# Causal masking of the diagonal block in the row-maximum pass of attention moved from TensorE to VectorE

A Trainium2 kernel in Tile, reviewed for correctness before it was run.

## The reference

~~~python
import numpy as np
import jax
import jax.numpy as jnp
def _softmax(x, axis=-1):
    return jax.nn.softmax(x, axis=axis)
def _gelu(x):
    return jax.nn.gelu(x, approximate=True)
def _silu(x):
    return jax.nn.silu(x)
def _sigmoid(x):
    return jax.nn.sigmoid(x)
def _layernorm(x, axis=-1, eps=1e-05):
    m = jnp.mean(x, axis=axis, keepdims=True)
    v = jnp.var(x, axis=axis, keepdims=True)
    return (x - m) / jnp.sqrt(v + eps)
def _scatter_add(tgt, idx, src, axis=0):
    return tgt.at[idx].add(src)
def _segment_sum(src, seg, n):
    return jax.ops.segment_sum(src, seg, n)
kernel_name = 'mk_seq_preln_d1_jaxref_r4_f66671'
def setup_inputs(seed: int=0):
    np.random.seed(seed)
    _w = jnp.asarray
    def _L0_attn_setup():
        import jax, jax.numpy as jnp
        import numpy as np
        import math
        N_HEAD = 16
        N_EMBD = 256
        HEAD_D = N_EMBD // N_HEAD
        BASE = 2500
        def rope(Y):
            d = Y.shape[-1]
            t = Y.shape[-2]
            theta = BASE ** (-2.0 * jnp.arange(d // 2, dtype=Y.dtype) / d)
            theta2 = jnp.concatenate([theta, theta], axis=0)
            pos = jnp.arange(1, t + 1, dtype=Y.dtype)
            C = pos[:, None] * theta2[None, :]
            cos, sin = (jnp.cos(C), jnp.sin(C))
            Y2 = jnp.concatenate([-Y[..., d // 2:], Y[..., :d // 2]], axis=-1)
            return Y * cos + Y2 * sin
        key = jax.random.key(seed)
        ks = jax.random.split(key, 9)
        s = 0.02
        x = jax.random.normal(ks[0], (4, 512, N_EMBD), dtype=jnp.float32)
        Wq = jax.random.normal(ks[1], (N_EMBD, N_EMBD), dtype=jnp.float32) * s
        bq = jnp.zeros((N_EMBD,), dtype=jnp.float32)
        Wk = jax.random.normal(ks[2], (N_EMBD, N_EMBD), dtype=jnp.float32) * s
        bk = jnp.zeros((N_EMBD,), dtype=jnp.float32)
        Wv = jax.random.normal(ks[3], (N_EMBD, N_EMBD), dtype=jnp.float32) * s
        bv = jnp.zeros((N_EMBD,), dtype=jnp.float32)
        Wo = jax.random.normal(ks[4], (N_EMBD, N_EMBD), dtype=jnp.float32) * s
        bo = jnp.zeros((N_EMBD,), dtype=jnp.float32)
        return {'x': x, 'Wq': Wq, 'bq': bq, 'Wk': Wk, 'bk': bk, 'Wv': Wv, 'bv': bv, 'Wo': Wo, 'bo': bo}
    _L0_attn_in = _L0_attn_setup()
    def _L0_ffn_setup():
        import jax, jax.numpy as jnp
        import numpy as np
        BLOCK = 16
        _GRID = jnp.array([0.0, 0.5, 1.0, 1.5, 2.0, 3.0, 4.0, 6.0], dtype=jnp.float32)
        _MID = jnp.array([0.25, 0.75, 1.25, 1.75, 2.5, 3.5, 5.0], dtype=jnp.float32)
        def fp4_quant_dequant(x):
            shape = x.shape
            xb = x.reshape(shape[:-1] + (shape[-1] // BLOCK, BLOCK))
            scale = jnp.max(jnp.abs(xb), axis=-1, keepdims=True) / 6.0
            scale = jnp.maximum(scale, jnp.float32(1e-12))
            xn = xb / scale
            idx = jnp.searchsorted(_MID, jnp.abs(xn))
            q = _GRID[idx] * jnp.sign(xn) * scale
            return q.reshape(shape)
        def fp4_linear(x, w):
            xq = fp4_quant_dequant(x)
            wq = fp4_quant_dequant(w)
            return jnp.einsum('bsk,nk->bsn', xq, wq)
        key = jax.random.key(seed)
        k1, k2, k3, k4 = jax.random.split(key, 4)
        H, I = (256, 704)
        x = jax.random.normal(k1, (4, 1024, H), dtype=jnp.float32)
        w_gate = jax.random.normal(k2, (I, H), dtype=jnp.float32) * 0.02
        w_up = jax.random.normal(k3, (I, H), dtype=jnp.float32) * 0.02
        w_down = jax.random.normal(k4, (H, I), dtype=jnp.float32) * 0.02
        return {'x': x, 'w_gate': w_gate, 'w_up': w_up, 'w_down': w_down}
    _L0_ffn_in = _L0_ffn_setup()
    _d = {'L0_attn_x': _L0_attn_in['x'], 'L0_attn_Wq': _L0_attn_in['Wq'], 'L0_attn_bq': _L0_attn_in['bq'], 'L0_attn_Wk': _L0_attn_in['Wk'], 'L0_attn_bk': _L0_attn_in['bk'], 'L0_attn_Wv': _L0_attn_in['Wv'], 'L0_attn_bv': _L0_attn_in['bv'], 'L0_attn_Wo': _L0_attn_in['Wo'], 'L0_attn_bo': _L0_attn_in['bo'], 'L0_ffn_w_gate': _L0_ffn_in['w_gate'], 'L0_ffn_w_up': _L0_ffn_in['w_up'], 'L0_ffn_w_down': _L0_ffn_in['w_down']}
    _x0 = _d['L0_attn_x']
    _d['L0_attn_x'] = jax.random.normal(jax.random.fold_in(jax.random.key(seed), 1), (2, 2048, 256), dtype=_x0.dtype)
    del _x0
    return _d
def reference(L0_attn_x, L0_attn_Wq, L0_attn_bq, L0_attn_Wk, L0_attn_bk, L0_attn_Wv, L0_attn_bv, L0_attn_Wo, L0_attn_bo, L0_ffn_w_gate, L0_ffn_w_up, L0_ffn_w_down):
    def _L0_attn_ref(x, Wq, bq, Wk, bk, Wv, bv, Wo, bo):
        import jax, jax.numpy as jnp
        import numpy as np
        import math
        N_HEAD = 16
        N_EMBD = 256
        HEAD_D = N_EMBD // N_HEAD
        BASE = 2500
        def rope(Y):
            d = Y.shape[-1]
            t = Y.shape[-2]
            theta = BASE ** (-2.0 * jnp.arange(d // 2, dtype=Y.dtype) / d)
            theta2 = jnp.concatenate([theta, theta], axis=0)
            pos = jnp.arange(1, t + 1, dtype=Y.dtype)
            C = pos[:, None] * theta2[None, :]
            cos, sin = (jnp.cos(C), jnp.sin(C))
            Y2 = jnp.concatenate([-Y[..., d // 2:], Y[..., :d // 2]], axis=-1)
            return Y * cos + Y2 * sin
        b, t, _ = x.shape
        def split_heads(y):
            return y.reshape(b, t, N_HEAD, HEAD_D).transpose(0, 2, 1, 3)
        q = split_heads(x @ Wq.T + bq)
        k = split_heads(x @ Wk.T + bk)
        v = split_heads(x @ Wv.T + bv)
        q, k = (rope(q), rope(k))
        scale = math.sqrt(HEAD_D)
        att = jnp.einsum('bhqd,bhkd->bhqk', q, k) / scale
        mask = jnp.tril(jnp.ones((t, t), dtype=bool))
        att = jnp.where(mask, att, -jnp.inf)
        att = jax.nn.softmax(att, axis=-1)
        y = jnp.einsum('bhqk,bhkd->bhqd', att, v)
        y = y.transpose(0, 2, 1, 3).reshape(b, t, N_EMBD)
        return y @ Wo.T + bo
    def _L0_ffn_ref(x, w_gate, w_up, w_down):
        import jax, jax.numpy as jnp
        import numpy as np
        BLOCK = 16
        _GRID = jnp.array([0.0, 0.5, 1.0, 1.5, 2.0, 3.0, 4.0, 6.0], dtype=jnp.float32)
        _MID = jnp.array([0.25, 0.75, 1.25, 1.75, 2.5, 3.5, 5.0], dtype=jnp.float32)
        def fp4_quant_dequant(x):
            shape = x.shape
            xb = x.reshape(shape[:-1] + (shape[-1] // BLOCK, BLOCK))
            scale = jnp.max(jnp.abs(xb), axis=-1, keepdims=True) / 6.0
            scale = jnp.maximum(scale, jnp.float32(1e-12))
            xn = xb / scale
            idx = jnp.searchsorted(_MID, jnp.abs(xn))
            q = _GRID[idx] * jnp.sign(xn) * scale
            return q.reshape(shape)
        def fp4_linear(x, w):
            xq = fp4_quant_dequant(x)
            wq = fp4_quant_dequant(w)
            return jnp.einsum('bsk,nk->bsn', xq, wq)
        gate = fp4_linear(x, w_gate)
        y = fp4_linear(x, w_up)
        h = jax.nn.silu(gate) * y
        return fp4_linear(h, w_down)
    x = L0_attn_x
    x = x + _L0_attn_ref(_layernorm(x, axis=-1), L0_attn_Wq, L0_attn_bq, L0_attn_Wk, L0_attn_bk, L0_attn_Wv, L0_attn_bv, L0_attn_Wo, L0_attn_bo)
    x = x + _L0_ffn_ref(_layernorm(x, axis=-1), L0_ffn_w_gate, L0_ffn_w_up, L0_ffn_w_down)
    return x
_drawn_inputs = setup_inputs
def setup_inputs(seed=0):
    import zlib
    import numpy as np
    out = dict(_drawn_inputs(seed))
    spreads = {'L0_attn_bq': (0.0, 0.8),
     'L0_attn_bk': (0.0, 0.8),
     'L0_attn_bv': (0.0, 0.3),
     'L0_attn_bo': (0.0, 0.1)}
    factors = {'L0_attn_Wq': 8.0, 'L0_attn_Wk': 8.0, 'L0_attn_Wv': 8.0}
    for name, (base, spread) in spreads.items():
        noise = np.random.default_rng([zlib.crc32(name.encode()), seed]).standard_normal(out[name].shape)
        drawn = base * np.exp(spread * noise) if base else spread * noise
        out[name] = jnp.asarray(drawn.astype(out[name].dtype))
    for name, factor in factors.items():
        out[name] = (out[name] * factor).astype(out[name].dtype)
    return out
~~~

## The kernel before

This version passed the check below.

~~~python
from contextlib import ExitStack
import concourse.bass as bass
import concourse.tile as tile
from concourse import mybir
from concourse._compat import with_exitstack
from concourse.masks import make_identity
F32 = mybir.dt.float32
F32R = mybir.dt.float32r
BF16 = mybir.dt.bfloat16
I32 = mybir.dt.int32
AF = mybir.ActivationFunctionType
ALU = mybir.AluOpType
AX = mybir.AxisListType
PSUM = bass.MemoryType.PSUM
P = 128
N_HEAD = 16
HD = 16
SLOT = 32
STRIP = 64
GROUP = 4
NG = N_HEAD // GROUP
NDUO = N_HEAD // 2
AUG = HD + 1
ROPE_BASE = 2500
LN_EPS = 1e-5
NEG = -1.0e30
CH = 512
TPC = CH // P
BLOCK = 16
ORDERED = (
    mybir.EngineType.PE,
    mybir.EngineType.DVE,
    mybir.EngineType.Activation,
    mybir.EngineType.Pool,
)
MAGIC = 1.5 * 2.0**22
EXPONENT = 0x7F800000
NUDGE = 1.0 - 1.5 * 2.0**-23
def merged(*lists):
    lists = [x for x in lists if x]
    done = [0] * len(lists)
    out = []
    while any(d < len(x) for d, x in zip(done, lists)):
        i = min(
            (i for i in range(len(lists)) if done[i] < len(lists[i])),
            key=lambda i: (done[i] + 0.5) / len(lists[i]),
        )
        out.append(lists[i][done[i]])
        done[i] += 1
    return out
@with_exitstack
def layer_kernel(
    ctx: ExitStack,
    tc: tile.TileContext,
    x: bass.AP,
    wq: bass.AP,
    bq: bass.AP,
    wk: bass.AP,
    bk: bass.AP,
    wv: bass.AP,
    bv: bass.AP,
    wo: bass.AP,
    bo: bass.AP,
    w_gate: bass.AP,
    w_up: bass.AP,
    w_down: bass.AP,
    rope: bass.AP,
    out: bass.AP,
):
    nc = tc.nc
    B, T, E = x.shape
    I = w_gate.shape[0]
    NT = T // P
    NC = T // CH
    KE = E // P
    KI = -(-I // P)
    IH = I // 2
    NBLK = E // P
    DUOS = NDUO // NBLK
    HEADS = N_HEAD // NBLK
    const = ctx.enter_context(tc.tile_pool(name="const", bufs=1))
    qry = ctx.enter_context(tc.tile_pool(name="qry", bufs=5))
    spill = ctx.enter_context(
        tc.tile_pool(name="spill", bufs=4, space=bass.MemoryType.DRAM)
    )
    att = ctx.enter_context(tc.tile_pool(name="att", bufs=2))
    exps = ctx.enter_context(tc.tile_pool(name="exps", bufs=4))
    pre = ctx.enter_context(tc.tile_pool(name="pre", bufs=1))
    ffn = ctx.enter_context(tc.tile_pool(name="ffn", bufs=2))
    ps_s = ctx.enter_context(tc.tile_pool(name="ps_s", bufs=3, space=PSUM))
    ps_a = ctx.enter_context(tc.tile_pool(name="ps_a", bufs=1, space=PSUM))
    ps_m = ctx.enter_context(tc.tile_pool(name="ps_m", bufs=1, space=PSUM))
    ident = const.tile([P, P], F32, name="ident")
    make_identity(nc, ident)
    def triangle(name, sign):
        full = pre.tile([P, 2, P], F32, tag="xnT", name="tri")
        nc.gpsimd.memset(full, 0.0)
        for strip in range(2):
            part = full[strip * STRIP : (strip + 1) * STRIP]
            nc.gpsimd.affine_select(
                out=part,
                in_=part,
                compare_op=ALU.is_ge,
                fill=NEG,
                base=0,
                pattern=[[-sign * STRIP, 2], [sign, P]],
                channel_multiplier=-sign,
            )
        t = const.tile([P, 2, P], BF16, name=name)
        nc.vector.tensor_copy(t, full)
        return t
    mask_q = triangle("mask_q", 1)
    mask_k = triangle("mask_k", -1)
    pick = const.tile([P, STRIP], BF16, name="pick")
    for strip in range(2):
        rows = slice(strip * STRIP, (strip + 1) * STRIP)
        nc.vector.tensor_copy(pick[rows], ident[rows, rows])
    less = []
    for d in range(2):
        flat = pre.tile([P, P], F32, tag="cs", name="flat")
        nc.gpsimd.memset(flat, 0.0)
        for h in range(2):
            r = STRIP * h + SLOT * d
            nc.gpsimd.memset(flat[r : r + SLOT], -1.0)
        t = const.tile([P, P], F32R, name=f"less{d}")
        nc.vector.tensor_copy(t, flat)
        less.append(t)
    minus_half = const.tile([P, 1], F32, name="minus_half")
    nc.gpsimd.memset(minus_half, -0.5)
    mslots = const.tile([P, TPC, GROUP, SLOT], F32, name="mslots")
    nc.gpsimd.memset(mslots, 0.0)
    bqk = const.tile([P, 2, 2, NBLK], F32, name="bqk")
    brows = pre.tile([4 * NBLK, P], F32, tag="xn", name="brows", bufs=3)
    for i, vec in enumerate((bq, bk)):
        plain = vec.rearrange("(n o) -> n o", n=NBLK)
        nc.scalar.dma_start(brows[i * NBLK : (i + 1) * NBLK], plain)
        rows = brows[(2 + i) * NBLK : (3 + i) * NBLK]
        for s in range(2):
            nc.scalar.dma_start(
                rows.rearrange("n (h s e) -> n h s e", s=2, e=HD // 2)[:, :, s],
                plain.rearrange("n (h s e) -> n h s e", s=2, e=HD // 2)[:, :, 1 - s],
            )
    bvb = const.tile([P, E], F32, name="bvb")
    bob = const.tile([P, E], F32, name="bob")
    nc.scalar.dma_start(bvb, bv.partition_broadcast(P))
    nc.scalar.dma_start(bob, bo.partition_broadcast(P))
    kTs, vs = {}, {}
    for c in range(NC):
        for blk in range(NBLK):
            kTs[c, blk] = const.tile([P, DUOS, CH], F32R, name=f"kT{c}_{blk}")
            v = const.tile([P, TPC * HEADS * AUG + HD], F32, name=f"v{c}_{blk}")
            vs[c, blk] = v
    wqkT = const.tile([P, KE, 2, 2, E], F32, name="wqkT")
    wvT = const.tile([P, KE, E], F32, name="wvT")
    woT = const.tile([P, KE, E], F32, name="woT")
    wgT = const.tile([P, KE, I], F32, name="wgT")
    wuT = const.tile([P, KE, I], F32, name="wuT")
    wdT = const.tile([P, KI, E], F32, name="wdT")
    def small(cols, name):
        return ps_m.tile([P, CH], F32, tag="pm", name=name)[:, :cols]
    last = {}
    seen = 0
    def in_order():
        nonlocal seen
        made = nc.cur_bb.bb.instructions
        new = []
        for ins in reversed(made):
            if len(new) == len(made) - seen:
                break
            new.append(ins)
        for ins in reversed(new):
            if ins.engine not in ORDERED:
                continue
            if ins.engine in last:
                tc.add_manual_dep(
                    ins,
                    last[ins.engine],
                    mybir.DependencyInfo(
                        mybir.DependencyClass.NoSync, mybir.DependencyReason.DATA
                    ),
                    reason="order of tracing",
                )
            last[ins.engine] = ins.name
        seen = len(made)
    def deviation(pool, src):
        stats = pool.tile([P, 6], F32, tag="stats", name="stats")
        mv = pool.tile([P, 2], F32, tag="mv", name="mv")
        ve = pool.tile([P, 1], F32, tag="ve", name="ve")
        rstd = pool.tile([P, 1], F32, tag="rstd", name="rstd")
        nc.vector.bn_stats(stats, src)
        nc.vector.bn_aggr(mv, stats)
        nc.gpsimd.tensor_scalar(ve, mv[:, 1:2], LN_EPS, 1.0, ALU.add, ALU.mult)
        nc.gpsimd.tensor_tensor(rstd, ve, minus_half, ALU.pow)
        return mv, rstd
    def normed(dst, src, mv, rstd):
        nc.vector.tensor_scalar(dst, src, mv[:, 0:1], rstd, ALU.subtract, ALU.mult)
    def fp4(src, engine=nc.gpsimd, step_of=None):
        r, n = src.shape
        nb = n // BLOCK
        def blocks(t):
            return t.rearrange("p (n k) -> p n k", k=BLOCK)
        def spread(t):
            return t.unsqueeze(2).to_broadcast([r, nb, BLOCK])
        scale = ffn.tile([P, nb], F32, tag=f"scale{n}", name="scale")[:r]
        def scaled():
            inv = ffn.tile([P, nb], F32, tag=f"inv{n}", name="inv")[:r]
            nc.vector.tensor_reduce(
                scale, blocks(src), AX.X, ALU.max, apply_absolute_value=True
            )
            nc.vector.tensor_scalar(scale, scale, 1.0 / 6.0, 1e-12, ALU.mult, ALU.max)
            nc.vector.reciprocal(inv, scale)
            nc.gpsimd.tensor_scalar(inv, inv, NUDGE, 1.0, ALU.mult, ALU.mult)
            engine.tensor_tensor(blocks(src), blocks(src), spread(inv), ALU.mult)
        def rounded():
            if step_of:
                step = step_of("step")[:r, :n]
            else:
                step = ffn.tile([P, I], F32, tag="step", name="step", bufs=1)[:r, :n]
            nc.vector.tensor_scalar(
                step.bitcast(I32), src.bitcast(I32), EXPONENT, None, ALU.bitwise_and
            )
            nc.vector.tensor_scalar(step, step, 1.0, MAGIC, ALU.max, ALU.mult)
            engine.tensor_tensor(src, src, step, ALU.add)
            engine.tensor_tensor(src, src, step, ALU.subtract)
            engine.tensor_tensor(blocks(src), blocks(src), spread(scale), ALU.mult)
        return scaled, rounded
    def load_plain(w, tag, pool=pre):
        raw = pool.tile([P, KE, E], F32, tag=tag, name="wraw")
        nc.sync.dma_start(raw, w.rearrange("(r p) i -> p r i", p=P))
        return raw
    def transpose_plain(raw, put):
        pt = small(KE * E, "ptw").rearrange("p (k r o) -> p k r o", k=KE, r=KE)
        for k in range(KE):
            for r in range(KE):
                nc.tensor.transpose(pt[:, k, r, :], raw[:, r, k * P : (k + 1) * P], ident)
        put(pt.rearrange("p k r o -> p k (r o)"))
    def put_exchanged(i):
        def put(pt):
            nc.scalar.copy(wqkT[:, :, i, 0, :], pt)
            for k in range(KE):
                dst = wqkT[:, k, i, 1, :].rearrange("p (h s e) -> p h s e", s=2, e=HD // 2)
                src = pt[:, k].rearrange("p (h s e) -> p h s e", s=2, e=HD // 2)
                for s in range(2):
                    nc.scalar.copy(dst[:, :, s], src[:, :, 1 - s])
        return put
    def load_rounded(w, row, rows, col, cols, put):
        st = {}
        def load():
            raw = ffn.tile([P, E], F32, tag="xn", name="wr", bufs=2)[:rows, :cols]
            nc.sync.dma_start(raw, w[row : row + rows, col : col + cols])
            st["raw"] = raw
            st["scaled"], st["rounded"] = fp4(raw)
        def turn():
            pt = small(KE * P, "ptr").rearrange("p (k o) -> p k o", k=KE)
            for k in range(0, cols, P):
                n = min(P, cols - k)
                nc.tensor.transpose(
                    pt[:n, k // P, :rows], st["raw"][:, k : k + n], ident[:rows, :rows]
                )
            put(pt)
        return [
            (0, load),
            (3, lambda: st["scaled"]()),
            (2, lambda: st["rounded"]()),
            (4, turn),
        ]
    def weight_items():
        items = []
        for w, wT in ((w_gate, wgT), (w_up, wuT)):
            for row in range(0, I, P):
                rows = min(P, I - row)
                def put(pt, wT=wT, row=row, rows=rows):
                    nc.scalar.copy(wT[:, :, row : row + rows], pt[:, :, :rows])
                items.append(load_rounded(w, row, rows, 0, E, put))
        for row in range(0, E, P):
            for col in range(0, I, E):
                cols = min(E, I - col)
                def put(pt, row=row, col=col, cols=cols):
                    for k in range(0, cols, P):
                        n = min(P, cols - k)
                        nc.scalar.copy(
                            wdT[:n, (col + k) // P, row : row + P], pt[:n, k // P, :]
                        )
                items.append(load_rounded(w_down, row, P, col, cols, put))
        return items
    xnTs, qTs = {}, {}
    def norm_steps(b, c):
        st = {}
        def load(i):
            t = c * TPC + i
            if i == 0:
                xnTs[b, c] = pre.tile([P, KE, CH], F32, tag="xnT", name="xnT")
            st[i] = pre.tile([P, E], F32, tag="xn", name="xin", bufs=3)
            nc.sync.dma_start(st[i], x[b, t * P : (t + 1) * P, :])
        def spread(i):
            st[i] = st[i], *deviation(pre, st[i])
        def norm(i):
            st[i], *by = st[i]
            normed(st[i], st[i], *by)
        def turn(i):
            pt = small(KE * P, "ptx").rearrange("p (k o) -> p k o", k=KE)
            for k in range(KE):
                nc.tensor.transpose(pt[:, k, :], st[i][:, k * P : (k + 1) * P], ident)
            nc.scalar.copy(xnTs[b, c][:, :, i * P : (i + 1) * P], pt)
        steps = []
        for i in range(TPC + 3):
            for what, lag in ((turn, 3), (norm, 2), (spread, 1), (load, 0)):
                if 0 <= i - lag < TPC:
                    steps.append((1, lambda what=what, at=i - lag: what(at)))
        return steps
    def project_steps(b, c, blk):
        cols = slice(blk * P, (blk + 1) * P)
        st = {}
        def begin():
            if b == 0:
                nc.gpsimd.memset(vs[c, blk], 1.0)
            st["cs"] = pre.tile([P, 2, CH], F32, tag="cs", name="cs")
            nc.sync.dma_start(
                st["cs"].rearrange("p s q -> p (s q)"),
                rope[:, c * 2 * CH : (c + 1) * 2 * CH],
            )
        def product(i):
            xnT = xnTs[b, c]
            pj = ps_s.tile([P, 2, CH], F32, tag="ps", name="pj")
            t1 = pre.tile([P, CH], F32, tag="t1", name="t1")
            t2 = pre.tile([P, CH], F32R, tag="t2", name="t2")
            for half in range(2):
                for k in range(KE):
                    nc.tensor.matmul(
                        pj[:, half, :],
                        lhsT=wqkT[:, k, i, half, cols],
                        rhs=xnT[:, k, :],
                        start=(k == 0),
                        stop=(k == KE - 1),
                    )
            for half in range(2):
                nc.vector.scalar_tensor_tensor(
                    (t1, t2.bitcast(F32))[half],
                    pj[:, half, :],
                    bqk[:, half, i, blk : blk + 1],
                    st["cs"][:, half, :],
                    ALU.add,
                    ALU.mult,
                )
            nc.gpsimd.tensor_tensor(t1, t1, t2.bitcast(F32), ALU.add)
            st["turned"] = t1, t2
        def laid_out(i):
            t1, t2 = st["turned"]
            high = pre.tile([P, CH], F32R, tag="high", name="high")
            nc.scalar.copy(high, t1)
            nc.gpsimd.tensor_tensor(t2, t1, high.bitcast(F32), ALU.subtract)
            parts = spill.tile([DUOS, 2, 2, HD, CH], F32, tag="parts", name="parts")
            for part, src in enumerate((high, t2)):
                nc.sync.dma_start(
                    parts[:, :, part].rearrange("d h e q -> (d h) e q"), src.bitcast(F32)
                )
            per = DUOS // 2
            if i == 0:
                for half in range(2):
                    qTs[b, c, 2 * blk + half] = qry.tile(
                        [P, per, CH], F32R, tag="qT", name="qT"
                    )
            for h in range(2):
                for half in range(2):
                    at = STRIP * h + SLOT * half
                    if i == 0:
                        for pair in range(2):
                            nc.sync.dma_start(
                                qTs[b, c, 2 * blk + pair][at : at + SLOT].bitcast(F32),
                                parts[per * pair : per * (pair + 1), h].rearrange(
                                    "d s e q -> (s e) d q"
                                ),
                            )
                    else:
                        src = parts[:, h, half].rearrange("d e q -> e d q")
                        for twice in range(2):
                            to = at + HD * twice
                            nc.sync.dma_start(
                                kTs[c, blk][to : to + HD].bitcast(F32), src
                            )
        def values():
            pv = small(CH, "pv").rearrange("p (i o) -> p i o", i=TPC)
            for i in range(TPC):
                for k in range(KE):
                    nc.tensor.matmul(
                        pv[:, i, :],
                        lhsT=xnTs[b, c][:, k, i * P : (i + 1) * P],
                        rhs=wvT[:, k, cols],
                        start=(k == 0),
                        stop=(k == KE - 1),
                    )
            nc.vector.tensor_tensor(
                vs[c, blk][:, : TPC * HEADS * AUG].rearrange(
                    "p (i h e) -> p i h e", i=TPC, e=AUG
                )[:, :, :, 1:],
                pv.rearrange("p i (h e) -> p i h e", e=HD),
                bvb[:, cols]
                .rearrange("p (h e) -> p h e", e=HD)
                .unsqueeze(1)
                .to_broadcast([P, TPC, HEADS, HD]),
                ALU.add,
            )
        return [
            (0, begin),
            (4, lambda: product(0)),
            (5, lambda: laid_out(0)),
            (4, lambda: product(1)),
            (5, lambda: laid_out(1)),
            (1, values),
        ]
    def strips(t, h, *rest):
        return t[(slice(STRIP * h, STRIP * (h + 1)), *rest)]
    def masked(sc, h, col, mask):
        for half in range(2):
            at = STRIP * half
            nc.tensor.matmul(
                sc[:, h, col + at : col + at + STRIP],
                lhsT=strips(mask, h, half),
                rhs=strips(pick, h),
                start=False,
                stop=(half == 1),
            )
    maxima = {}
    def max_steps(b, c, g):
        steps = []
        st = {}
        def one(i, kc, d):
            qT = qTs[b, c, g]
            kT = kTs[kc, g // 2]
            if "mx" not in st:
                st["mx"] = att.tile([P, TPC, 2, 2], F32, tag="mx", name="mx")
            if (kc, d) == (0, 0) and c:
                st["parts"] = att.tile([P, 2, 2, NC], F32, tag="parts", name="parts", bufs=3)
            duo = 2 * (g % 2) + d
            cols = CH if kc < c else (i + 1) * P
            sc = ps_s.tile([P, 2, CH], F32, tag="ps", name="sc")
            for h in range(2):
                nc.tensor.matmul(
                    sc[:, h, :cols],
                    lhsT=strips(qT, h, d, slice(i * P, (i + 1) * P)),
                    rhs=strips(kT, h, duo, slice(0, cols)),
                    start=True,
                    stop=(kc < c),
                )
            if kc == c:
                for h in range(2):
                    masked(sc, h, cols - P, mask_q)
            dst = st["mx"][:, i, :, d : d + 1] if c == 0 else st["parts"][:, :, d, kc : kc + 1]
            nc.vector.tensor_reduce(dst, sc[:, :, :cols], AX.X, ALU.max)
            if c and (kc, d) == (c, 1):
                nc.vector.tensor_reduce(
                    st["mx"][:, i].rearrange("p h d -> p (h d)"),
                    st["parts"][:, :, :, : c + 1].rearrange("p h d k -> p (h d) k"),
                    AX.X,
                    ALU.max,
                )
        def split():
            mx = st["mx"].rearrange("p i h d -> p i (h d)")
            nc.vector.tensor_copy(mslots[:, :, :, 0].bitcast(F32R), mx)
            nc.vector.tensor_tensor(mslots[:, :, :, 1], mx, mslots[:, :, :, 0], ALU.subtract)
        def turn():
            pt = small(CH, "ptm").rearrange("p (i q) -> p i q", i=TPC)
            for i in range(TPC):
                nc.tensor.transpose(
                    pt[:, i, :], mslots[:, i].rearrange("p s d -> p (s d)"), ident
                )
            mT = att.tile([P, CH], F32R, tag="mT", name="mT")
            nc.scalar.copy(mT, pt.rearrange("p i q -> p (i q)"))
            maxima[b, c, g] = mT
        for i in range(TPC):
            for kc in range(c + 1):
                for d in range(2):
                    steps.append(lambda i=i, kc=kc, d=d: one(i, kc, d))
        return steps, split, turn
    rows = {}
    def value_steps(b, c, g):
        nk = TPC * (c + 1)
        st = {}
        def offset(j):
            return max(0, j - TPC * c) * P
        def score(j, d):
            qT = qTs[b, c, g]
            kT = kTs[j // TPC, g // 2]
            mT = maxima[b, c, g]
            off = offset(j)
            duo = 2 * (g % 2) + d
            sc = ps_s.tile([P, 2, CH], F32, tag="ps", name="sx")
            ex = exps.tile([P, 2, CH], F32, tag="ex", name="ex")
            st[j, d] = ex
            jj = (j % TPC) * P
            for h in range(2):
                nc.tensor.matmul(
                    sc[:, h, off:],
                    lhsT=strips(kT, h, duo, slice(jj, jj + P)),
                    rhs=strips(qT, h, d, slice(off, CH)),
                    start=True,
                    stop=False,
                )
            for h in range(2):
                nc.tensor.matmul(
                    sc[:, h, off:],
                    lhsT=strips(less[d], h),
                    rhs=strips(mT, h, slice(off, CH)),
                    start=False,
                    stop=(j < TPC * c),
                )
            if j >= TPC * c:
                for h in range(2):
                    masked(sc, h, off, mask_k)
            nc.scalar.activation(ex[:, :, off:], sc[:, :, off:], AF.Exp, scale=HD**-0.5)
        def weigh(j):
            if j == 0:
                st["av"] = ps_a.tile([P, CH], F32, tag="av", name="av")
            v = vs[j // TPC, g // 2]
            off = offset(j)
            for d in range(2):
                for h in range(2):
                    s = 2 * d + h
                    at = ((j % TPC) * HEADS + GROUP * (g % 2) + s) * AUG
                    nc.tensor.matmul(
                        st["av"][SLOT * s : SLOT * (s + 1), off:],
                        lhsT=v[:, at : at + SLOT],
                        rhs=st[j, d][:, h, off:],
                        start=(j == 0),
                        stop=(j == nk - 1),
                    )
        def close():
            st["avs"] = att.tile([P, CH], F32, tag="avs", name="avs", bufs=1)
            nc.scalar.copy(st["avs"], st["av"])
        def divide():
            pt = small(CH, "pty").rearrange("p (i s d) -> p i s d", i=TPC, s=GROUP)
            for i in range(TPC):
                nc.tensor.transpose(
                    pt[:, i].rearrange("p s d -> p (s d)"),
                    st["avs"][:, i * P : (i + 1) * P],
                    ident,
                )
            den = att.tile([P, TPC, GROUP, 1], F32, tag="den", name="den")
            nc.vector.reciprocal(den, pt[:, :, :, 0:1])
            if g == 0:
                rows[b, c] = att.tile([P, TPC, E], F32, tag="y", name="y")
            wide = GROUP * HD
            nc.vector.tensor_tensor(
                rows[b, c][:, :, g * wide : (g + 1) * wide].rearrange(
                    "p i (s d) -> p i s d", d=HD
                ),
                pt[:, :, :, 1:AUG],
                den.to_broadcast([P, TPC, GROUP, HD]),
                ALU.mult,
            )
        steps = []
        for j in range(nk):
            for d in range(2):
                steps.append(lambda j=j, d=d: score(j, d))
            if j:
                steps.append(lambda j=j: weigh(j - 1))
        steps.append(lambda: weigh(nk - 1))
        steps.append(close)
        return steps, divide
    def transposed(src, dst):
        n = src.shape[1]
        for k0 in range(0, n, CH):
            pt = small(CH, "pth").rearrange("p (k o) -> p k o", o=P)
            full = min(TPC, (n - k0) // P)
            rest = min(CH, n - k0) - full * P
            for k in range(full + (rest > 0)):
                m = P if k < full else rest
                at = k0 + k * P
                nc.tensor.transpose(pt[:m, k, :], src[:, at : at + m], ident)
            k1 = k0 // P
            nc.scalar.copy(dst[:, k1 : k1 + full, :], pt[:, :full, :])
            if rest:
                nc.scalar.copy(dst[:rest, k1 + full, :], pt[:rest, full, :])
    def ffn_steps(b, c, i, last=False):
        st = {}
        t = c * TPC + i
        own = None
        def token(slot, tag, bufs):
            nonlocal own
            if not last:
                return ffn.tile([P, E], F32, tag=tag, name=tag, bufs=bufs)
            if own is None:
                own = qry.tile([P, TPC, E], F32, tag="qT", name="own")
            return own[:, slot, :]
        def wide(tag):
            if not last:
                return ffn.tile([P, KI * P], F32, tag=tag, name=tag, bufs=1)
            return exps.tile([P, 2 * CH], F32, tag="ex", name=tag)[:, : KI * P]
        def load():
            st["x0"] = token(0, "x0", 1)
            nc.sync.dma_start(st["x0"], x[b, t * P : (t + 1) * P, :])
        def turn_attended():
            nc.gpsimd.tensor_tensor(st["x0"], st["x0"], bob, ALU.add)
            st["yT"] = token(1, "xT", 2).rearrange("p (k o) -> p k o", k=KE)
            transposed(rows[b, c][:, i, :], st["yT"])
        def attended():
            po = small(E, "po")
            for k in range(KE):
                nc.tensor.matmul(
                    po,
                    lhsT=st["yT"][:, k, :],
                    rhs=woT[:, k, :],
                    start=(k == 0),
                    stop=(k == KE - 1),
                )
            st["x1"] = token(2, "x1", 2)
            nc.vector.tensor_tensor(st["x1"], po, st["x0"], ALU.add)
            st["by"] = deviation(ffn, st["x1"])
        def scaled():
            st["xn"] = token(3, "xn", 2)
            normed(st["xn"], st["x1"], *st["by"])
            first, st["rounded"] = fp4(
                st["xn"], step_of=(lambda _: token(0, "x0", 1)) if last else None
            )
            first()
        def turn_normed():
            st["xrT"] = token(1, "xT", 2).rearrange("p (k o) -> p k o", k=KE)
            transposed(st["xn"], st["xrT"])
        def gated(wT, what):
            pg = ps_s.tile([P, 2, CH], F32, tag="ps", name="pg")
            for half in range(2):
                for k in range(KE):
                    nc.tensor.matmul(
                        pg[:, half, :IH],
                        lhsT=st["xrT"][:, k, :],
                        rhs=wT[:, k, half * IH : (half + 1) * IH],
                        start=(k == 0),
                        stop=(k == KE - 1),
                    )
            if what == "gate":
                st["h"] = wide("h")[:, :I].rearrange("p (a n) -> p a n", a=2)
                nc.scalar.activation(st["h"], pg[:, :, :IH], AF.Tanh, scale=0.5)
                nc.vector.scalar_tensor_tensor(
                    st["h"], st["h"], 1.0, pg[:, :, :IH], ALU.add, ALU.mult
                )
            else:
                nc.vector.scalar_tensor_tensor(
                    st["h"], pg[:, :, :IH], 0.5, st["h"], ALU.mult, ALU.mult
                )
        def scaled_gated():
            st["hf"] = st["h"].rearrange("p a n -> p (a n)")
            first, st["rounded"] = fp4(
                st["hf"], nc.vector if last else nc.gpsimd, wide if last else None
            )
            first()
        def turn_gated():
            st["hrT"] = wide("hrT").rearrange("p (k o) -> p k o", k=KI)
            transposed(st["hf"][:, :CH], st["hrT"])
        def turn_rest():
            transposed(st["hf"][:, CH:], st["hrT"][:, TPC:, :])
        def down():
            po = small(E, "pd")
            for k in range(KI):
                n = min(P, I - k * P)
                nc.tensor.matmul(
                    po,
                    lhsT=st["hrT"][:n, k, :],
                    rhs=wdT[:n, k, :],
                    start=(k == 0),
                    stop=(k == KI - 1),
                )
            nc.vector.tensor_tensor(st["x1"], po, st["x1"], ALU.add)
            nc.sync.dma_start(out[b, t * P : (t + 1) * P, :], st["x1"])
        return [
            (0, load),
            (3, turn_attended),
            (1.5, attended),
            (3, scaled),
            (2, lambda: st["rounded"]()),
            (4, turn_normed),
            (1.5, lambda: gated(wgT, "gate")),
            (2, lambda: gated(wuT, "up")),
            (2, scaled_gated),
            (3, lambda: st["rounded"]()),
            (6, turn_gated),
            (1, turn_rest),
            (1.5, down),
        ]
    order = [(b, c) for b in range(B) for c in range(NC)]
    slots = NG * len(order)
    def run(steps):
        for step in steps:
            step()
            in_order()
    def placed(steps, lo, hi):
        lags = [lag for lag, _ in steps]
        lags[0] = 0
        at, out = 0, []
        for lag, step in zip(lags, (step for _, step in steps)):
            at += lag
            out.append((lo + (hi - lo) * at / max(sum(lags), 1), step))
        return out
    place = [0]
    for n in range(slots + 1):
        cost = 0.4 * (order[n // NG][1] + 1) if n < slots else 0
        if n:
            cost += 0.6 * (order[(n - 1) // NG][1] + 1)
        place.append(place[-1] + cost)
    main = []
    left, before, behind, divides = [], [], [], []
    for n in range(slots + 1):
        now, end = [], []
        if n < slots:
            now, split, turn = max_steps(*order[n // NG], n % NG)
            end = [split]
        lead = merged(now[:4], behind)
        late = 8 if n < slots else 0
        values = before[: len(before) - late]
        behind = before[len(before) - late :]
        steps = lead + left + divides[n - 2 : n - 1] * (n > 1)
        steps += merged(now[4:], values) + end
        if n < slots:
            left = [turn]
            before, divide = value_steps(*order[n // NG], n % NG)
            divides.append(divide)
        else:
            steps.append(divides[-1])
        lo, hi = place[n : n + 2]
        main += [(lo + (hi - lo) * i / len(steps), step) for i, step in enumerate(steps)]
    side = []
    done = 0.1
    for m in range(1, NBLK * len(order)):
        k, blk = divmod(m, NBLK)
        at, use = place[2 * m - 2], place[2 * m]
        lo = max(done, at + 0.3 * (place[2 * m - 1] - at))
        hi = use - 0.5
        if blk == 0:
            side += placed(norm_steps(*order[k]), done, lo)
        steps = project_steps(*order[k], blk)
        if order[k][1] == 0 and k:
            free = (place[2 * m - 1] + place[2 * m]) / 2
            side += placed(steps[:4], lo, free - 0.1)
            side += placed(steps[4:], free, free + 0.2)
        else:
            side += placed(steps, lo, hi)
        done = hi
    items = weight_items()
    share = 8.0 / (len(items) + 1)
    for i, steps in enumerate(items):
        side += placed(steps, i * share, (i + 1.9) * share)
    raw_o = []
    side.append((0.2, lambda: raw_o.append(load_plain(wo, "y", att))))
    side.append(
        (1.0, lambda: transpose_plain(raw_o[0], lambda pt: nc.scalar.copy(woT, pt)))
    )
    ready = [(place[NG * k + NG + 1] + place[NG * k + NG + 2]) / 2 for k in range(len(order) - 1)]
    ready[0] = max(ready[0], 8.2)
    end = place[slots]
    at = 0
    for k in range(len(order) - 1):
        lo = max(at, ready[k])
        last_k = NC - 1 if k < NC - 1 else len(order) - 1
        until = ready[last_k] if k < NC - 1 else end
        at = lo + (until - lo) / (last_k - k)
        if NG * k + 10 < slots:
            at = min(at, lo + (place[NG * k + 10] - lo) / 0.85)
        share = (at - lo) / TPC
        for i in range(TPC):
            side += placed(
                ffn_steps(*order[k], i), lo + i * share, lo + (i + 1.25) * share
            )
    rest = [step for _, step in norm_steps(*order[0])]
    run([rest[0]])
    raw_q = load_plain(wq, "t1")
    run(rest[1:3])
    steps = [step for _, step in project_steps(*order[0], 0)]
    raw_k = load_plain(wk, "high")
    run([steps[0]])
    raw_v = load_plain(wv, "t2")
    transpose_plain(raw_q, put_exchanged(0))
    pt = small(4 * NBLK, "ptb")
    nc.tensor.transpose(pt, brows, ident[: 4 * NBLK, : 4 * NBLK])
    nc.scalar.copy(bqk.rearrange("p a b c -> p (a b c)"), pt)
    run(rest[3:])
    transpose_plain(raw_k, put_exchanged(1))
    run([steps[1]])
    transpose_plain(raw_v, lambda pt: nc.scalar.copy(wvT, pt))
    run(steps[2:])
    run(step for _, step in sorted(main + side, key=lambda at: at[0]))
    tail = []
    at = [0, 0, 1.5, 5.5, 8, 11, 12, 14.5, 17.3, 20, 26.7, 27.2, 28.2]
    for i in range(TPC):
        for n, (_, step) in enumerate(ffn_steps(*order[-1], i, True)):
            tail.append((at[n] + i * (3.5 if n < 6 else 9.5), step))
    run(step for _, step in sorted(tail, key=lambda at: at[0]))
    print("FREE", __import__("concourse.tile").tile.free_sbuf_bytes_per_partition(tc))
def rope_table(t):
    import numpy as np
    half = HD // 2
    theta = np.float32(ROPE_BASE) ** (
        np.float32(-2.0) * np.arange(half, dtype=np.float32) / np.float32(HD)
    )
    theta = np.concatenate([theta, theta]).astype(np.float32)
    angle = np.arange(1, t + 1, dtype=np.float32)[:, None] * theta[None, :]
    sign = np.where(np.arange(HD) < half, -1.0, 1.0).astype(np.float32)
    both = np.stack([np.cos(angle), np.sin(angle) * sign], axis=1).astype(np.float32)
    both = both.reshape(t // CH, CH, 2, HD).transpose(3, 0, 2, 1).reshape(HD, -1)
    return np.ascontiguousarray(np.tile(both, (P // HD, 1)))
_INS = [
    "L0_attn_x",
    "L0_attn_Wq",
    "L0_attn_bq",
    "L0_attn_Wk",
    "L0_attn_bk",
    "L0_attn_Wv",
    "L0_attn_bv",
    "L0_attn_Wo",
    "L0_attn_bo",
    "L0_ffn_w_gate",
    "L0_ffn_w_up",
    "L0_ffn_w_down",
]
def kernel(**inputs):
    import numpy as _np
    import concourse.bacc as _bacc
    import concourse.tile as _tile
    from concourse import mybir as _mybir
    from concourse.bass_utils import run_bass_kernel_spmd as _run
    nc = _bacc.Bacc("TRN2", target_bir_lowering=False, num_devices=1)
    given = {name: _np.ascontiguousarray(inputs[name]) for name in _INS}
    shape = given["L0_attn_x"].shape
    given["rope"] = rope_table(shape[1])
    arrays, args = {}, []
    for name, a in given.items():
        arrays[f"in_{name}_dram"] = a
        args.append(
            nc.dram_tensor(
                f"in_{name}_dram", a.shape, _mybir.dt.from_np(a.dtype), kind="ExternalInput"
            ).ap()
        )
    args.append(
        nc.dram_tensor("out_0_dram", shape, _mybir.dt.float32, kind="ExternalOutput").ap()
    )
    with _tile.TileContext(nc) as tc:
        layer_kernel(tc, *args)
    r = _run(nc, [arrays], core_ids=[0])
    return r.results[0]["out_0_dram"]
~~~

## The change

The maximum pass no longer adds the causal mask into PSUM with bf16 mask matmuls. It reduces the unmasked columns directly, and handles the 128-column diagonal block with a fused VectorE add-and-max against an fp32 triangle `ahead`, seeded with the maximum of the columns before it. This removes four small matmuls from TensorE per diagonal step. The value pass keeps its PSUM mask `mask_k`.

~~~diff
--- before.py
+++ after.py
@@ -108,10 +108,20 @@
             )
         t = const.tile([P, 2, P], BF16, name=name)
         nc.vector.tensor_copy(t, full)
         return t
-    mask_q = triangle("mask_q", 1)
     mask_k = triangle("mask_k", -1)
+    ahead = const.tile([P, P], F32, name="ahead")
+    nc.gpsimd.memset(ahead, 0.0)
+    nc.gpsimd.affine_select(
+        out=ahead,
+        in_=ahead,
+        compare_op=ALU.is_ge,
+        fill=NEG,
+        base=0,
+        pattern=[[-1, P]],
+        channel_multiplier=1,
+    )
     pick = const.tile([P, STRIP], BF16, name="pick")
     for strip in range(2):
         rows = slice(strip * STRIP, (strip + 1) * STRIP)
         nc.vector.tensor_copy(pick[rows], ident[rows, rows])
@@ -428,10 +438,12 @@
             qT = qTs[b, c, g]
             kT = kTs[kc, g // 2]
             if "mx" not in st:
                 st["mx"] = att.tile([P, TPC, 2, 2], F32, tag="mx", name="mx")
-            if (kc, d) == (0, 0) and c:
-                st["parts"] = att.tile([P, 2, 2, NC], F32, tag="parts", name="parts", bufs=3)
+            if (kc, d) == (0, 0):
+                st["parts"] = att.tile(
+                    [P, 2, 2, NC + 1], F32, tag="parts", name="parts", bufs=3
+                )
             duo = 2 * (g % 2) + d
             cols = CH if kc < c else (i + 1) * P
             sc = ps_s.tile([P, 2, CH], F32, tag="ps", name="sc")
             for h in range(2):
@@ -439,19 +451,35 @@
                     sc[:, h, :cols],
                     lhsT=strips(qT, h, d, slice(i * P, (i + 1) * P)),
                     rhs=strips(kT, h, duo, slice(0, cols)),
                     start=True,
-                    stop=(kc < c),
-                )
-            if kc == c:
-                for h in range(2):
-                    masked(sc, h, cols - P, mask_q)
-            dst = st["mx"][:, i, :, d : d + 1] if c == 0 else st["parts"][:, :, d, kc : kc + 1]
-            nc.vector.tensor_reduce(dst, sc[:, :, :cols], AX.X, ALU.max)
-            if c and (kc, d) == (c, 1):
+                    stop=True,
+                )
+            parts = st["parts"]
+            full = cols if kc < c else cols - P
+            if full:
+                at = kc if kc < c else NC
+                nc.vector.tensor_reduce(
+                    parts[:, :, d, at : at + 1], sc[:, :, :full], AX.X, ALU.max
+                )
+            if kc < c:
+                return
+            for h in range(2):
+                over = st["mx"][:, i, h, d : d + 1] if c == 0 else parts[:, h, d, c : c + 1]
+                nc.vector.tensor_tensor_reduce(
+                    out=att.tile([P, P], F32, tag="void", name="void", bufs=1),
+                    in0=sc[:, h, full:cols],
+                    in1=ahead,
+                    scale=1.0,
+                    scalar=parts[:, h, d, NC : NC + 1] if full else NEG,
+                    op0=ALU.add,
+                    op1=ALU.max,
+                    accum_out=over,
+                )
+            if c and d:
                 nc.vector.tensor_reduce(
                     st["mx"][:, i].rearrange("p h d -> p (h d)"),
-                    st["parts"][:, :, :, : c + 1].rearrange("p h d k -> p (h d) k"),
+                    parts[:, :, :, : c + 1].rearrange("p h d k -> p (h d) k"),
                     AX.X,
                     ALU.max,
                 )
         def split():
~~~

## The check

The check is the build for the chip, then a run in the instruction-level simulator with its race detector on. The run must end, and the outputs must be finite and agree with the reference within bounds. The ways it can end:

A. it passes
B. a data race: two accesses to the same memory (SBUF, PSUM or DRAM) that nothing orders, a PSUM bank conflict among them
C. a semaphore race: a wait that different increments can meet, or an increment or clear that is not ordered with a wait and can change what the wait sees
D. deadlock or hang: instructions wait on each other for ever, whether the build finds the cycle, the simulator stops, or the run times out
E. NaN or inf turns up in an output or on the way
F. wrong values: finite, but they differ from the reference by more than the check allows
G. a read of memory that was never written or still holds another tile's data, or an access out of bounds
H. the build refuses the kernel: no space, an operand or instruction that the hardware rules do not allow, or a check of the builder such as low-precision accumulation
I. the chip stops the program with an error

## The review, before the run

**Mask orientation.** In the maximum pass, partitions are queries and columns are keys. `pattern=[[-1, P]]` with `channel_multiplier=1` gives p − j. Elements with j > p get `NEG`, and the diagonal stays 0. The removed `mask_q` kept query ≥ key, which is the same set. `sc[:, h, full:cols]` starts at key i·128, the first query of tile i, so a single triangle serves every i and c.

**Unwritten reads in `parts`.** Its last dimension is now NC + 1 = 5.
- For kc < c, columns 0..c−1 are written for both h.
- At kc == c, column 4 (`NC`) is written only when `full` = i·128 is nonzero. It is read under the same test: `scalar=parts[:, h, d, NC : NC + 1] if full else NEG`.
- Column c is written by `accum_out` for each h and d. The closing reduce runs only at (kc, d) = (c, 1) and reads `: c + 1`. It therefore never touches column 4 or an unwritten column.
- For c == 0, the result goes straight to `mx[:, i, h, d : d + 1]`. All 16 entries are written before `split`.

**Tile slots.** `parts` is now taken for c == 0 too. Tile i is finished in trace order before tile i+1 is first written, so three slots suffice. For c == 0, i == 0 the tile is requested and never accessed. It should take no slot, since a slot is given at first write, but this is a new situation for the kernel. `void` has one slot. One VectorE instruction writes it and nothing reads it, so its reuse is ordered write after write on one engine.

**PSUM.** `sc` still spans two banks of `ps_s`: 3 × 2 + 1 + 1 = 8 banks. Each h writes its own bank with `start=True, stop=True`, and only columns below `cols` are read. The readers are one reduce and two fused instructions, all on VectorE and all traced before the slot's next tile. Tile derives the PE-to-DVE waits and the release from those accesses. The fused instruction has one PSUM tensor (`in0`) and one SBUF tensor (`ahead`), which respects the limit of one PSUM tensor input stated on the Trainium skill's PSUM page.

**Ordering on VectorE.** The reduce writes column 4, and the next instruction reads it as a pointer scalar. Both operands are tile views, so the dependency is visible to Tile. The `accum_out` target is column c or `mx`, which never overlaps the scalar. `in_order` only adds edges in trace order, so those edges alone make no cycle.

**Space.** `ahead` takes 512 bytes per partition, the same as the removed bf16 `mask_q`. `void` adds 512 bytes. `parts` grows from 64 to 80 bytes, padded to 96, times 3 slots. The net growth is about 608 bytes. Summing all pools gives roughly 206,850 bytes before the change, against about 212,990 usable, so it fits.

**Numerics.** Adding 0 is exact, and −1e30 plus a score is finite. Every row keeps its diagonal element, so the maximum is a real score. The softmax would also tolerate a slightly different offset, since `less` subtracts the same `mT` from numerator and denominator. No infinity can arise unless the maximum stays near −1e30, which the diagonal element rules out.

**Leftover uses.** `mask_q` has no remaining reader. `masked`, `pick` and `mask_k` are still used in `score`.

**Least trusted place.** The call `tensor_tensor_reduce` is new to this kernel. It relies on three things: `op1=ALU.max`, a `[P, 1]` operand as `scalar`, and that scalar acting as the start of the reduction. Whether `scalar` seeds the reduction or is applied per element, a max gives the same result. The remaining question is whether the builder accepts a per-partition operand there. The shapes agree: [128, 128] for `out`, `in0` and `in1`, and [128, 1] for `accum_out` and `scalar`, all fp32. The never-accessed `parts` tile comes second.

Chances: A 0.73, B 0.03, C 0.01, D 0.03, E 0.02, F 0.04, G 0.03, H 0.10, I 0.01.

Forecast: A

## The result

The version passed the check.

## An earlier try

An earlier version of this change produced NaN or inf:

~~~text
NonfiniteError: dt.float32@sx_477_set:[[1024, 128], [1, 1024]]_acted has 2 nonfinite elements, 0.00152587890625%
~~~

From that version to this one:

~~~diff
--- before.py
+++ after.py
@@ -92,6 +92,24 @@
     ps_m = ctx.enter_context(tc.tile_pool(name="ps_m", bufs=1, space=PSUM))
     ident = const.tile([P, P], F32, name="ident")
     make_identity(nc, ident)
+    def triangle(name, sign):
+        full = pre.tile([P, 2, P], F32, tag="xnT", name="tri")
+        nc.gpsimd.memset(full, 0.0)
+        for strip in range(2):
+            part = full[strip * STRIP : (strip + 1) * STRIP]
+            nc.gpsimd.affine_select(
+                out=part,
+                in_=part,
+                compare_op=ALU.is_ge,
+                fill=NEG,
+                base=0,
+                pattern=[[-sign * STRIP, 2], [sign, P]],
+                channel_multiplier=-sign,
+            )
+        t = const.tile([P, 2, P], BF16, name=name)
+        nc.vector.tensor_copy(t, full)
+        return t
+    mask_k = triangle("mask_k", -1)
     ahead = const.tile([P, P], F32, name="ahead")
     nc.gpsimd.memset(ahead, 0.0)
     nc.gpsimd.affine_select(
@@ -103,6 +121,10 @@
         pattern=[[-1, P]],
         channel_multiplier=1,
     )
+    pick = const.tile([P, STRIP], BF16, name="pick")
+    for strip in range(2):
+        rows = slice(strip * STRIP, (strip + 1) * STRIP)
+        nc.vector.tensor_copy(pick[rows], ident[rows, rows])
     less = []
     for d in range(2):
         flat = pre.tile([P, P], F32, tag="cs", name="flat")
@@ -185,7 +207,6 @@
     def fp4(src, engine=nc.gpsimd, step_of=None):
         r, n = src.shape
         nb = n // BLOCK
-        st = {}
         def blocks(t):
             return t.rearrange("p (n k) -> p n k", k=BLOCK)
         def spread(t):
@@ -200,22 +221,19 @@
             nc.vector.reciprocal(inv, scale)
             nc.gpsimd.tensor_scalar(inv, inv, NUDGE, 1.0, ALU.mult, ALU.mult)
             engine.tensor_tensor(blocks(src), blocks(src), spread(inv), ALU.mult)
-        def moved():
+        def rounded():
             if step_of:
                 step = step_of("step")[:r, :n]
             else:
                 step = ffn.tile([P, I], F32, tag="step", name="step", bufs=1)[:r, :n]
-            st["step"] = step
             nc.vector.tensor_scalar(
                 step.bitcast(I32), src.bitcast(I32), EXPONENT, None, ALU.bitwise_and
             )
             nc.vector.tensor_scalar(step, step, 1.0, MAGIC, ALU.max, ALU.mult)
             engine.tensor_tensor(src, src, step, ALU.add)
-        def back():
-            engine.tensor_tensor(src, src, st["step"], ALU.subtract)
-        def unscaled():
+            engine.tensor_tensor(src, src, step, ALU.subtract)
             engine.tensor_tensor(blocks(src), blocks(src), spread(scale), ALU.mult)
-        return scaled, moved, back, unscaled
+        return scaled, rounded
     def load_plain(w, tag, pool=pre):
         raw = pool.tile([P, KE, E], F32, tag=tag, name="wraw")
         nc.sync.dma_start(raw, w.rearrange("(r p) i -> p r i", p=P))
@@ -241,7 +259,7 @@
             raw = ffn.tile([P, E], F32, tag="xn", name="wr", bufs=2)[:rows, :cols]
             nc.sync.dma_start(raw, w[row : row + rows, col : col + cols])
             st["raw"] = raw
-            st["fp4"] = fp4(raw)
+            st["scaled"], st["rounded"] = fp4(raw)
         def turn():
             pt = small(KE * P, "ptr").rearrange("p (k o) -> p k o", k=KE)
             for k in range(0, cols, P):
@@ -252,11 +270,9 @@
             put(pt)
         return [
             (0, load),
-            (3, lambda: st["fp4"][0]()),
-            (2, lambda: st["fp4"][1]()),
-            (1, lambda: st["fp4"][2]()),
-            (1, lambda: st["fp4"][3]()),
-            (2, turn),
+            (3, lambda: st["scaled"]()),
+            (2, lambda: st["rounded"]()),
+            (4, turn),
         ]
     def weight_items():
         items = []
@@ -404,6 +420,16 @@
         ]
     def strips(t, h, *rest):
         return t[(slice(STRIP * h, STRIP * (h + 1)), *rest)]
+    def masked(sc, h, col, mask):
+        for half in range(2):
+            at = STRIP * half
+            nc.tensor.matmul(
+                sc[:, h, col + at : col + at + STRIP],
+                lhsT=strips(mask, h, half),
+                rhs=strips(pick, h),
+                start=False,
+                stop=(half == 1),
+            )
     maxima = {}
     def max_steps(b, c, g):
         steps = []
@@ -504,20 +530,12 @@
                     lhsT=strips(less[d], h),
                     rhs=strips(mT, h, slice(off, CH)),
                     start=False,
-                    stop=True,
-                )
+                    stop=(j < TPC * c),
+                )
+            if j >= TPC * c:
+                for h in range(2):
+                    masked(sc, h, off, mask_k)
             nc.scalar.activation(ex[:, :, off:], sc[:, :, off:], AF.Exp, scale=HD**-0.5)
-            if j >= TPC * c:
-                edge = ex[:, :, off : off + P]
-                nc.gpsimd.affine_select(
-                    out=edge,
-                    in_=edge,
-                    compare_op=ALU.is_ge,
-                    fill=0.0,
-                    base=0,
-                    pattern=[[0, 2], [1, P]],
-                    channel_multiplier=-1,
-                )
         def weigh(j):
             if j == 0:
                 st["av"] = ps_a.tile([P, CH], F32, tag="av", name="av")
@@ -619,10 +637,10 @@
         def scaled():
             st["xn"] = token(3, "xn", 2)
             normed(st["xn"], st["x1"], *st["by"])
-            st["fp4"] = fp4(
+            first, st["rounded"] = fp4(
                 st["xn"], step_of=(lambda _: token(0, "x0", 1)) if last else None
             )
-            st["fp4"][0]()
+            first()
         def turn_normed():
             st["xrT"] = token(1, "xT", 2).rearrange("p (k o) -> p k o", k=KE)
             transposed(st["xn"], st["xrT"])
@@ -649,8 +667,10 @@
                 )
         def scaled_gated():
             st["hf"] = st["h"].rearrange("p a n -> p (a n)")
-            st["fp4"] = fp4(st["hf"], nc.vector if last else nc.gpsimd, wide if last else None)
-            st["fp4"][0]()
+            first, st["rounded"] = fp4(
+                st["hf"], nc.vector if last else nc.gpsimd, wide if last else None
+            )
+            first()
         def turn_gated():
             st["hrT"] = wide("hrT").rearrange("p (k o) -> p k o", k=KI)
             transposed(st["hf"][:, :CH], st["hrT"])
@@ -674,17 +694,13 @@
             (3, turn_attended),
             (1.5, attended),
             (3, scaled),
-            (2, lambda: st["fp4"][1]()),
-            (1, lambda: st["fp4"][2]()),
-            (1, lambda: st["fp4"][3]()),
-            (2, turn_normed),
+            (2, lambda: st["rounded"]()),
+            (4, turn_normed),
             (1.5, lambda: gated(wgT, "gate")),
             (2, lambda: gated(wuT, "up")),
             (2, scaled_gated),
-            (3, lambda: st["fp4"][1]()),
-            (1.5, lambda: st["fp4"][2]()),
-            (1.5, lambda: st["fp4"][3]()),
-            (3, turn_gated),
+            (3, lambda: st["rounded"]()),
+            (6, turn_gated),
             (1, turn_rest),
             (1.5, down),
         ]
@@ -790,10 +806,10 @@
     run(steps[2:])
     run(step for _, step in sorted(main + side, key=lambda at: at[0]))
     tail = []
-    at = [0, 0, 1.5, 5.5, 8, 8.1, 8.2, 11, 12, 14.5, 17.3, 20, 20.1, 20.2, 26.7, 27.2, 28.2]
+    at = [0, 0, 1.5, 5.5, 8, 11, 12, 14.5, 17.3, 20, 26.7, 27.2, 28.2]
     for i in range(TPC):
         for n, (_, step) in enumerate(ffn_steps(*order[-1], i, True)):
-            tail.append((at[n] + i * (3.5 if n < 8 else 9.5), step))
+            tail.append((at[n] + i * (3.5 if n < 6 else 9.5), step))
     run(step for _, step in sorted(tail, key=lambda at: at[0]))
     print("FREE", __import__("concourse.tile").tile.free_sbuf_bytes_per_partition(tc))
 def rope_table(t):
~~~

## Why

**What the change relies on: the row maximum covers only the allowed keys, so the value pass has to mask the same keys.** After the change, as before it, the maximum for query p runs over keys up to p only. `ahead` holds 0 where p − j ≥ 0 and `NEG` elsewhere, and `op0=ALU.add, op1=ALU.max` applies it to `sc[:, h, full:cols]`.

The value pass must therefore remove later keys before the exponential. It does so in PSUM: `masked(sc, h, off, mask_k)` stands before `nc.scalar.activation(ex[:, :, off:], sc[:, :, off:], AF.Exp, scale=HD**-0.5)`. A later key has about −1e30 added and its exponential is 0.

The earlier try bears on this point. The printed difference leaves `max_steps` untouched, so that try already had the same VectorE maximum. What it lacked was the mask before Exp. It exponentiated every score and then zeroed later keys with `affine_select(... fill=0.0 ...)` on `ex`. Its report names two nonfinite elements in the activation's result on an `sx` tile.

The pattern `[[1024, 128], [1, 1024]]` is a whole 128 × 1024 tile, so `off` was 0, which means j ≤ 4c. For j < 4c every key precedes every query and lies under the maximum, so those exponents stay near or below 0. That leaves j = 4c, the first diagonal block, where later keys occur in columns 0 to 126 of each half. A later key may exceed the causal maximum by any amount. With scale 0.25, fp32 Exp overflows once the raw gap passes about 355.

The other difference, `fp4` split into more steps, works on FFN weights and activations and never feeds `sx`.

**Unwritten columns of `parts`.** For c > 0, the closing reduce reads `: c + 1`. Columns 0 to c − 1 come from earlier chunks and column c from `accum_out`, for both h and both d. Column `NC` is written only under `if full:` and read only in `parts[:, h, d, NC : NC + 1] if full else NEG`. A closing slice that included column `NC` would read it unwritten at i == 0, where `full` is 0 (not run).

**Seed and accumulation.** For i > 0 the plain reduce over `:full` comes first in the code and the fused instruction then reads its result as a `[P, 1]` scalar. Both are tile views on VectorE, so Tile sees the dependence, and the race detector reported nothing. The builder accepted that operand, and the outputs agreed with the reference.

**Matmul groups.** With the mask matmuls gone, each h has one matmul into its own bank, with `start=True` and `stop=True`, and only columns below `cols` are read. Leaving `stop=(kc < c)` would have left the diagonal group without its closing flag (effect not run).

**The untouched tile.** At c == 0, i == 0 a `parts` tile is requested and never written. The build accepted this.

**Not settled.** Score values from the failing try are not printed. The overflow reading rests on tile shape, element count and the difference. Assuming independent draws, raw scores spread by only about 29, so how a gap near 355 arose is not shown. No run isolates the fused instruction's treatment of `scalar`, and no free-space figure is printed.

## On a chip

The Trainium skill's VectorE page says a `[P, 1]` statistic used by the next Vector instruction as its scalar reads stale without a semaphore or an instruction between them, so on a chip the seeded maximum of h = 0 depends on the wait that Tile places, which is not printed. Nothing shown says how the chip itself treats the `scalar` of `tensor_tensor_reduce`, or what the change gains in time.

## The review in hindsight

The forecast was right. The steps that decided it were the column-by-column account of `parts` and the reading that every causal row keeps its diagonal element.

One numerical argument was incomplete: "No infinity can arise unless the maximum stays near −1e30, which the diagonal element rules out." A sound maximum over allowed keys says nothing about keys outside it. The earlier try, with the same maximum pass, let later keys reach Exp unmasked and gave nonfinite values, most likely for that reason. The review did record that "`masked`, `pick` and `mask_k` are still used in `score`", but filed it under leftover names. The line that keeps later keys from overflowing Exp is `masked(sc, h, off, mask_k)` ahead of `AF.Exp`, and its place in the code shows this without a run.

The total of "roughly 206,850 bytes" was stated without its sum. The net growth of 608 bytes does follow from the shapes and the padding to 32 bytes. The doubt about `tensor_tensor_reduce` was well placed and was closed by running it: the earlier try, with the same `max_steps`, already got past the build.

## What to carry to other kernels

When a softmax maximum covers only the allowed keys, check that the pass computing the exponential masks the forbidden keys before Exp. Zeroing them afterwards leaves Exp free to overflow on scores the maximum never bounded. When masking moves in one of two passes, check the bound between them in both directions. For a partial-result buffer filled under a condition, match each read's condition and slice against the writes.
